# A change to a kernel

A Trainium2 kernel in raw Bass. Each change is traced through the code before it is run; then its result is given, and at the end why.

## The inputs

From the reference program:

~~~python
kernel_name = 'mk_decoder_postln_d1_seqx_r8_951b7f'
~~~

The reference program's inputs, by name, type and shape:

~~~text
x: float32 [32, 64, 256]
ctx_512: float32 [32, 64, 64]
L0_attn_Wq: float32 [256, 256]
L0_attn_Wk: float32 [256, 256]
L0_attn_Wv: float32 [256, 256]
L0_attn_Wg: float32 [256, 256]
L0_attn_Wp: float32 [256, 256]
L0_xattn_Wq: float32 [2048, 256]
L0_xattn_w_kc_q: float32 [16, 128, 192]
L0_xattn_w_kc_kv: float32 [16, 128, 64]
L0_xattn_W_qr: float32 [16, 192, 64]
L0_xattn_W_kr: float32 [16, 64, 64]
L0_xattn_Wo: float32 [256, 2048]
L0_ffn_gate_weight: float32 [32, 256]
L0_ffn_gate_up_proj: float32 [32, 192, 256]
L0_ffn_down_proj: float32 [32, 256, 96]
L0_ffn_layer_alpha: float32 []
~~~

## The kernel

This version passes the check below. Parts that the changes do not touch are left out, as marked.

~~~python
from contextlib import ExitStack
import numpy as np
import concourse.bass as bass
from concourse import mybir
F32 = mybir.dt.float32
F32R = mybir.dt.float32r
I32 = mybir.dt.int32
ALU = mybir.AluOpType
ACT = mybir.ActivationFunctionType
AX = mybir.AxisListType.X
P = 128
D = 256
KC = D // P
SEQ = 64
TOKENS = 32 * SEQ
TILES = 4
BT = TILES * P
BLOCKS = TOKENS // BT
SEQS = BT // SEQ
PAIRS = 8
# ... lines 21 to 23 left out
EXPERTS = 32
INTER = 96
TOPK = 8
TAU = 0.05
GROUP = 4
ROWS = GROUP * INTER // P
SHARE = INTER // ROWS
GROUPS = EXPERTS // GROUP
# ... lines 32 to 35 left out
def build(nc, a, out, c_dram):
    ctx = ExitStack()
    sb = lambda stack, name, shape, dt=F32: stack.enter_context(nc.sbuf_tensor(name, shape, dt))
    sem = lambda name: ctx.enter_context(nc.semaphore(name))
    x2T_all = sb(ctx, "x2T_all", [P, KC, TOKENS])
    c_all = sb(ctx, "c_all", [P, BLOCKS * TILES, EXPERTS])
    ident = sb(ctx, "ident", [P, P])
# ... lines 43 to 59 left out
    u_w = sb(att, "u_w", [P, PAIRS, D])
# ... lines 61 to 66 left out
    x1 = sb(att, "x1", [P, TILES, D])
    x2T = sb(att, "x2T", [P, KC, BT])
    gate_w = sb(att, "gate_w", [P, KC, EXPERTS])
# ... lines 70 to 73 left out
    rt = sb(att, "rt", [P, 4, TILES, EXPERTS])
# ... lines 75 to 87 left out
    ct = flat[:, 2048:3072].rearrange("p (r s) -> p r s", s=P)
# ... lines 89 to 101 left out
    cT = sb(ffn, "cT", [P, TOKENS])
# ... lines 103 to 118 left out
    def gate_up(w, kc, gu, j):
        o = (kc * 2 + gu) * GW + j * P
        return w[:, o:o + P]
    def down(w, j, m):
        o = GU + j * D + m * P
# ... lines 124 to 129 stand in the diff
    s_zero = sem("zeros_ready")
    s_aps, s_ahi, s_alo = sem("a_in_psum"), sem("a_hi_ready"), sem("a_lo_ready")
# ... lines 132 to 143 left out
    s_y, s_x1 = sem("attn_out_in_psum"), sem("x1_ready")
    s_bd, s_bdt, s_bdT = sem("kv_diagonal_ready"), sem("kvT_in_psum"), sem("kvT_ready")
    s_r1 = sem("attn_residual_ready")
    s_x1c = sem("x1_copied")
    s_th = sem("tanh_ready")
    s_x1t, s_x1hi, s_x1lo = sem("x1T_in_psum"), sem("x1T_hi_ready"), sem("x1T_lo_ready")
    s_q, s_rp, s_rope = sem("q_big_in_psum"), sem("rope_products_ready"), sem("roped_ready")
    s_qr, s_lq = sem("latent_q_in_psum"), sem("latent_q_ready")
    s_sc, s_sub, s_exp, s_nrm = sem("xscores_in_psum"), sem("shifted_ready"), sem("exp_ready"), sem("weights_ready")
    s_tp, s_at = sem("weightsT_in_psum"), sem("weightsT_ready")
    s_av, s_ct = sem("latent_ctx_in_psum"), sem("latent_ctx_ready")
    s_uo, s_r2, s_x2 = sem("xattn_out_in_psum"), sem("xattn_residual_ready"), sem("x2_ready")
    s_x2t, s_x2T = sem("x2T_in_psum"), sem("x2T_ready")
    s_lg = sem("logits_in_psum")
    s_lsub, s_lexp, s_c = sem("logits_shifted"), sem("logits_exp_ready"), sem("routing_ready")
    s_kept = sem("block_results_kept")
    s_own_v, s_kprod = sem("vector_own_steps"), sem("kv_products_ready")
    s_seqfree = sem("kv_diagonal_free")
    s_fload = [sem("even_expert_weights_loaded"), sem("odd_expert_weights_loaded")]
    s_fhi, s_flo = sem("expert_weights_hi"), sem("expert_weights_lo")
    s_ctp, s_cT, s_cdram = sem("cT_in_psum"), sem("cT_ready"), sem("cT_stored")
# ... lines 165 to 167 left out
    s_sg, s_su, s_hc = sem("silu_ready"), sem("silu_up_ready"), sem("hidden_ready")
    s_hhi, s_hlo = sem("hidden_hi_ready"), sem("hidden_lo_ready")
    s_d, s_acc = sem("down_step_done"), sem("accumulated")
    s_ft, s_res, s_out = sem("ffn_out_in_psum"), sem("result_ready"), sem("result_stored")
    class Own:
# ... lines 173 to 180 left out
        def restart(self):
            self.need()
            self.eng.sem_clear(self.s)
            self.n = 0
    def split_matmuls(pe, dst, l_hi, l_lo, r_hi, r_lo, first, last, check=False):
# ... lines 186 to 188 left out
    def rsqrt(dve, own, value, y, t):
        own.need()
        own.step(dve.tensor_scalar(y.bitcast(I32), value.bitcast(I32), -0.5, RSQRT_SEED, ALU.mult, ALU.add))
        for _ in range(4):
# ... lines 193 to 197 left out
            own.step(dve.scalar_tensor_tensor(out=y, in0=t, scalar=1.5, in1=y, op0=ALU.add, op1=ALU.mult))
    STEPS = 2 * BLOCKS * ROWS
    NB = 2 * BLOCKS
    def place(k):
        return k // (BLOCKS * ROWS) % 2, k // ROWS % BLOCKS, k % ROWS
    cols = lambda n: slice(n * BT, (n + 1) * BT)
    def over_groups(eng, body):
        body(0, True, False)
# ... lines 206 to 227 stand in the diff
            act.wait_ge(s_x2T, 4 * BLOCKS)
        else:
            act.wait_ge(s_q, 24 * BLOCKS)
            act.wait_ge(s_kept, 32 * LAST + 1)
        act.activation(y_hi[:, :, cols(n)], src, ACT.Copy).then_inc(s_yhi, 1)
    def y_lo_out(pool, n):
        src = x2T[:] if n == LAST else x2T_all[:, :, cols(n)]
        pool.wait_ge(s_yhi, n + 1)
        pool.tensor_tensor(y_lo[:, :, cols(n)], src, y_hi[:, :, cols(n)].bitcast(F32), ALU.subtract).then_inc(s_ylo, 1)
    def f_hi_out(act, w, part):
        s = slice(part * 768, (part + 1) * 768)
        act.activation(f_hi[:, w, s], f_raw[:, w, s], ACT.Copy).then_inc(s_fhi, 1)
    def f_lo_out(pool, w, g):
# ... lines 241 to 249 stand in the diff
                act.wait_ge(s_hc, base + k + 1)
                if not first or k >= 3:
                    act.wait_ge(s_d, base + k - 2)
                act.activation(h_hi[:, k % 3], hc[:, k % 2], ACT.Copy).then_inc(s_hhi, 1)
            for k in range(STEPS):
                act.wait_ge(s_g, base + k + 1)
                if not first or k >= 2:
                    act.wait_ge(s_su, base + k - 1)
# ... lines 258 to 264 stand in the diff
                if 4 <= k < 7:
                    if k == 4:
                        act.wait_ge(s_fload[1], it * 32 + 32)
                    f_hi_out(act, 1, k - 4)
                if 14 <= k < 17 and not last:
# ... lines 270 to 273 left out
            if last:
                hi(STEPS - 1)
        over_groups(act, body)
    def ffn_pool(pool):
        y_lo_out(pool, LAST)
        def body(it, first, last):
            f_lo_out(pool, 1, 2 * it + 1)
# ... lines 281 to 287 stand in the diff
        def load_c(w, g, n):
            rows = c_dram[g, :, cols(n)].unsqueeze(1).broadcast_to((GROUP, SHARE, BT))
            sp.dma_start(cb[:, w, cols(n)], rows).then_inc(s_cb[w][n], 16)
        def store_c(n):
            sp.wait_ge(s_cT, n + 1)
            sp.dma_start(c_dram.rearrange("g e t -> (g e) t")[:, cols(n)], cT[0:EXPERTS, cols(n)]).then_inc(s_cdram, 16)
            sp.wait_ge(s_cdram, 16 * n + 16)
            load_c(0, 0, n)
            load_c(1, 1, n)
        sp.wait_ge(s_qr, PAIRS * BLOCKS)
        sp.wait_ge(s_q, 24 * BLOCKS)
        sp.wait_ge(s_kept, 32 * LAST + 1)
        load(0, 0)
# ... lines 301 to 307 stand in the diff
                sp.wait_ge(s_flo, 2 * it + w + 1)
                load(w, 2 * it + w + 2)
            for w in range(2):
                for n in range(BLOCKS):
                    sp.wait_ge(s_hc, it * STEPS + w * (STEPS // 2) + ROWS * (n + 1))
                    load_c(w, 2 * it + w + 2, n)
        for n in range(BLOCKS):
# ... lines 315 to 322 stand in the diff
            y = ps[:, f:f + 2, :].rearrange("p k (t d) -> p (k t) d", d=D)
            own.need()
            if part == 0:
                dve.wait_ge(s_ft, n + 1)
                for t in range(TILES):
                    own.step(dve.bn_stats(fst[:, t, :], y[:, t]))
            elif part == 1:
# ... lines 330 to 339 left out
        def body(it, first, last):
            base = it * STEPS
# ... lines 342 to 347 left out
            def accumulate(nb):
                n = nb % BLOCKS
                if first and nb == LAST:
                    dve.wait_ge(s_kept, 32 * LAST + 17)
                dve.wait_ge(s_d, base + ROWS * (nb + 1))
                dve.wait_ge(s_acc, it * NB + nb + 1)
                dve.tensor_tensor(acc[:, :, cols(n)], acc[:, :, cols(n)], ps[:, 6:8, :], ALU.add).then_inc(s_acc, 1)
            for k in range(STEPS):
                if (k - 5) % ROWS == 0 and (not first or k >= 5):
                    accumulate((k - 5) // ROWS)
                w, n, j = place(k)
                dve.wait_ge(s_sg, base + k + 1)
                dve.wait_ge(s_up, base + k + 1)
                dve.tensor_tensor(su[:, k % 2], sg[:, k % 2], bank(2 * (k % 2) + 1), ALU.mult).then_inc(s_su, 1)
                if j == 0:
                    dve.wait_ge(s_cb[w][n], it * 16 + 16)
                dve.wait_ge(s_su, base + k + 1)
# ... lines 365 to 383 stand in the diff
                w, n, j = place(k)
                f = 2 * (k % 2)
                if k % (STEPS // 2) == 0:
                    pe.wait_ge(s_fhi, 3 * (2 * it + w) + 3)
# ... lines 388 to 395 stand in the diff
                    for kc in range(KC):
                        mm = split_matmuls(pe, bank(f + gu), gate_up(f_hi[:, w], kc, gu, j), gate_up(f_lo[:, w], kc, gu, j),
                                           y_hi[:, kc, cols(n)], y_lo[:, kc, cols(n)], kc == 0, kc == KC - 1)
                    mm.then_inc(s, 1)
            def dn(k):
# ... lines 401 to 407 stand in the diff
                    mm = split_matmuls(pe, bank(6 + m), down(f_hi[:, w], j, m), down(f_lo[:, w], j, m),
                                       h_hi[:, k % 3], h_lo[:, k % 3], j == 0, j == ROWS - 1)
# ... lines 410 to 417 stand in the diff
                        c = n * BT + t * P
                        mm = pe.transpose(ps[:, f + t // 2, (t % 2) * D + m * P:(t % 2) * D + (m + 1) * P],
                                          acc[:, m, c:c + P], ident[:])
                mm.then_inc(s_ft, 1)
            for k in range(STEPS):
# ... lines 423 to 449 stand in the diff
        def load_x(b):
            sp.dma_start(xb[:], a["x"][b]).then_inc(s_xb, 16)
        def load_kv(b):
            for h in range(2):
                sp.dma_start(kv[64 * h:64 * h + 64, :, :], a["ctx_512"][b]).then_inc(s_kv, 16)
        load_x(0)
        sp.dma_start(ident[:], a["ident"]).then_inc(s_ident, 16)
# ... lines 457 to 460 left out
        for dst, src in (
            (l_qr[0:64, :, 0, 0:96], qr[:, :, 0, 0:96]), (l_qr[0:64, :, 1, 0:96], qr[:, :, 0, 96:192]),
            (l_qr[64:128, :, 0, 96:128], qr[:, :, 1, 0:32]), (l_qr[64:128, :, 1, 96:128], qr[:, :, 1, 96:128]),
            (l_qr[64:128, :, 2, 0:64], qr[:, :, 1, 32:96]), (l_qr[64:128, :, 2, 64:128], qr[:, :, 1, 128:192]),
            (r_kr[0:64, :, 0:64], kr[:, :, 0, :]), (r_kr[64:128, :, 64:128], kr[:, :, 1, :]),
        ):
# ... lines 467 to 469 left out
        load_kv(0)
        sp.dma_start(raw_kcq, a["L0_xattn_w_kc_q"]).then_inc(s_raw1, 16)
        sp.dma_start(raw_wq, a["L0_xattn_Wq"]).then_inc(s_raw1, 16)
        sp.wait_ge(s_wlo, 4)
        sp.dma_start(raw_kv, a["L0_xattn_w_kc_kv"]).then_inc(s_raw3, 16)
        for dst, name in ((ropeq[:], "ropeq"), (rev_index[:], "rev_index"), (gate_w[:], "L0_ffn_gate_weight")):
            sp.dma_start(dst, a[name]).then_inc(s_tables, 16)
# ... lines 477 to 496 stand in the diff
        pool.memset(bd[:, :, :], 0.0).then_inc(s_zero, 1)
        pool.wait_ge(s_const, 3 * 16)
        pool.wait_ge(s_zero, 2)
        cosk = ropek[:, 0, :].unsqueeze(1).broadcast_to((P, SEQS, DC))
        def rope_kv(b):
            pool.wait_ge(s_kv, 32 * b + 32)
            for lo, src in ((0, 32), (32, 0)):
# ... lines 504 to 507 left out
        def diagonal(b):
            pool.wait_ge(s_kprod, 3 * b + 3)
            for h in range(2):
                r = slice(64 * h, 64 * h + 64)
                if h:
                    pool.wait_ge(s_bd, 2 * b + 1)
                pool.tensor_tensor(bd[r, :, 64 * h:64 * h + 64], kv[r], kt[r], ALU.add).then_inc(s_bd, 1)
            pool.wait_ge(s_bd, 2 * b + 2)
# ... lines 516 to 522 stand in the diff
                for k in range(3):
                    pool.wait_ge(s_rp, 24 * b + 3 * p + k + 1)
                    if p >= 2 and k == 0:
                        pool.wait_ge(s_qr, 8 * b + p - 1)
                    pool.tensor_tensor(roped[:, p % 2, k], prod[:, 2 * k], prod[:, 2 * k + 1], ALU.add)\
                        .then_inc(s_rope, 1)
        def cross(b, following):
            if following:
                rope_kv(b + 1)
                pool.wait_ge(s_seqfree, b + 1)
                diagonal(b + 1)
            else:
                for n in range(LAST):
                    y_lo_out(pool, n)
                    if n == 0:
                        f_lo_out(pool, 0, 0)
# ... lines 539 to 541 left out
    def _(act):
        def squares(b):
            act.wait_ge(s_xb, 16 * b + 16)
            for t in range(TILES):
                act.activation(xn[:, t], xb[:, t], ACT.Square, accum_out=ss[:, t:t + 1]).then_inc(s_ss, 1)
        def xT_hi_out(b, m, s_in, s_done):
            act.wait_ge(s_in, 2 * b + m + 1)
            act.activation(xT_hi[:, m], bank((6, 7)[m]), ACT.Copy).then_inc(s_done, 1)
# ... lines 550 to 555 stand in the diff
                .then_inc(s_bdT, 1)
        def a_hi_out(k):
            p, kc = k // KC, k % KC
            act.wait_ge(s_aps, k + 1)
            act.activation(a_hi[:, kc, p, :], ps[:, k % 4, 0:384], ACT.Copy).then_inc(s_ahi, 1)
        def linear(b):
            squares(b)
# ... lines 563 to 576 left out
            for p in range(PAIRS):
                act.wait_ge(s_ups, p + 1)
                act.activation(u_w[:, p, :], ps[:, 4 + p % 2, 0:D], ACT.Copy).then_inc(s_u, 1)
            xT_hi_out(b, 0, s_x1t, s_x1hi)
            xT_hi_out(b, 1, s_x1t, s_x1hi)
            for k in range(12, 16):
# ... lines 583 to 592 stand in the diff
                act.activation(rt[:, 1], rt[:, 0], ACT.Exp).then_inc(s_lexp, 1)
# ... lines 594 to 599 stand in the diff
                act.wait_ge(s_sub, 4 * b + t + 1)
                act.activation(e[:, t % 2], e[:, t % 2], ACT.Exp).then_inc(s_exp, 1)
            def turned(t):
                act.wait_ge(s_tp, 4 * b + t + 1)
                act.activation(at[:, t % 2], ps[:, 2:4, :].rearrange("p k (r s) -> p (k r) s", s=P), ACT.Copy)\
                    .then_inc(s_at, 1)
            def context(t):
                for h in range(2):
# ... lines 608 to 676 stand in the diff
        bc = lambda x, n: x.unsqueeze(2).broadcast_to((P, x.shape[1], n))
        def norm_rows(src, t0, n, s_done):
            for t in range(t0, t0 + n):
                own.step(dve.bn_stats(stats[:, t, :], src[:, t]))
# ... lines 681 to 691 left out
        def rms(b):
            dve.wait_ge(s_ss, 4 * b + 4)
            own.need()
            own.step(dve.tensor_scalar(nt[:, 0], ss, 1.0 / D, RMS_EPS, ALU.mult, ALU.add))
            rsqrt(dve, own, nt[:, 0], nt[:, 1], nt[:, 2])
            own.need()
            for t in range(TILES):
                dve.tensor_scalar(xn[:, t], xb[:, t], nt[:, 1, t:t + 1], None, ALU.mult).then_inc(s_xn, 1)
# ... lines 700 to 729 left out
        def linear(b):
# ... lines 731 to 758 left out
            own.restart()
        t64 = lambda ap: ap.rearrange("p (s n) -> p s n", n=SEQ)
        def times(dst, src, table, r=slice(0, P), o=slice(0, P)):
# ... lines 762 to 770 stand in the diff
                        dve.wait_ge(s_rope, 24 * b + 3 * p - 2 + k)
                    if k < 2:
                        dve.wait_ge(s_q, 24 * b + 3 * p + 2)
                        times(2 * k, f + k, 2 * k)
                        times(2 * k + 1, f + 1 - k, 2 * k + 1).then_inc(s_rp, 1)
                    else:
                        dve.wait_ge(s_q, 24 * b + 3 * p + 3)
# ... lines 778 to 787 stand in the diff
            if t == 0:
                dve.wait_ge(s_rope, 24 * b + 24)
            if t >= 2:
                dve.wait_ge(s_tp, 4 * b + t - 1)
            sc = ps[:, 0:2, :].rearrange("p k (h l) -> p (k h) l", l=SEQ)
            own.need()
            own.step(dve.tensor_reduce(mx[:, t % 2], sc, AX, ALU.max))
            own.need()
            dve.tensor_tensor(heads(e[:, t % 2]), sc, bc(mx[:, t % 2], SEQ), ALU.subtract).then_inc(s_sub, 1)
        def normalise(b, t):
            dve.wait_ge(s_exp, 4 * b + t + 1)
            own.need()
            own.step(dve.tensor_reduce(sm[:, 0], heads(e[:, t % 2]), AX, ALU.add))
            own.need()
# ... lines 802 to 812 stand in the diff
        r0, r1, r2, r3 = (rt[:, k] for k in range(4))
        row = lambda k: rs[:, k, :]
        rb = lambda k: bc(row(k), EXPERTS)
        def tt(o, x, y, op):
            own.need()
            own.step(dve.tensor_tensor(o, x, y, op))
# ... lines 819 to 826 stand in the diff
            dve.tensor_tensor(r0, lg, rb(0), ALU.subtract).then_inc(s_lsub, 1)
        def route(b, part):
            if part == 0:
                dve.wait_ge(s_lexp, b + 1)
                red(row(1), r1, ALU.add)
# ... lines 832 to 861 left out
            else:
# ... lines 863 to 874 left out
                dve.wait_ge(s_kept, 32 * b + 1)
                dve.tensor_tensor(r3, r2, rb(2), ALU.mult).then_inc(s_c, 1)
# ... lines 877 to 922 stand in the diff
            for t in range(TILES):
                pe.wait_ge(s_in, 4 * b + t + 1)
                mm = pe.transpose(ps[:, 6 + m, t * P:(t + 1) * P], xn[:, t, m * P:(m + 1) * P], ident[:])
            mm.then_inc(s_done, 1)
        def projection(b, i):
# ... lines 928 to 932 left out
            if w == 2:
                for t in (2 * m, 2 * m + 1):
                    s = slice(t * P, (t + 1) * P)
                    for kc in range(KC):
                        mm = split_matmuls(pe, ps[:, 6 + m, (t % 2) * D:(t % 2 + 1) * D], xT_hi[:, kc, s],
                                           xT_lo[:, kc, s], w_hi[:, w, kc, :], w_lo[:, w, kc, :],
                                           kc == 0, kc == KC - 1)
            else:
                s = slice(m * P, (m + 1) * P)
                for kc in range(KC):
                    mm = split_matmuls(pe, bank(6 + m), w_hi[:, w, kc, s], w_lo[:, w, kc, s], xT_hi[:, kc, :],
                                       xT_lo[:, kc, :], kc == 0, kc == KC - 1)
            mm.then_inc(s_pj, 1)
        def self_scores(b):
            pe.wait_ge(s_th, 8 * b + 7)
            for t in range(TILES):
                s = slice(t * P, (t + 1) * P)
                for kc in range(KC):
                    mm = pe.matmul(ps[:, 6, s], kT[:, kc, s], qT[:, kc, s], start=kc == 0, stop=kc == KC - 1)
            mm.then_inc(s_st, 1)
        def self_context(b, m):
            if m == 0:
                pe.wait_ge(s_th, 8 * b + 8)
                pe.wait_ge(s_pa, 6 * b + 6)
                pe.wait_ge(s_sm, b + 1)
            for t in range(TILES):
                s = slice(t * P, (t + 1) * P)
                mm = pe.matmul(ps[:, 7 - m, s], v[:, t, m * P:(m + 1) * P], st[:, s], start=True, stop=True)
            mm.then_inc(s_ot, 1)
        def attn_out(b, i):
            pe.wait_ge(s_og, 2 * b + 2)
            for t in (2 * i, 2 * i + 1):
                for kc in range(KC):
                    mm = pe.matmul(ps[:, 7 - i, (t % 2) * D:(t % 2 + 1) * D], gT[:, kc, t * P:(t + 1) * P],
                                   wp[:, kc, :], start=kc == 0, stop=kc == KC - 1)
            mm.then_inc(s_y, 1)
        def turn_kv(b, i):
            pe.wait_ge(s_bd, 2 * b + 2)
            pe.wait_ge(s_x1lo, 2 * b + i + 1)
            for q in range(4 * i, 4 * i + 4):
                mm = pe.transpose(ps[:, 6 + i, (q % 4) * P:(q % 4 + 1) * P], bd[:, q, :], ident[:])
            mm.then_inc(s_bdt, 1)
        def fold_m():
            pe.wait_ge(s_raw2, 8 * 16)
            for p in range(PAIRS):
                if p >= 2:
                    pe.wait_ge(s_m, p - 1)
                for t in range(3):
                    mm = pe.matmul(ps[:, 4 + p % 2, t * P:(t + 1) * P], l_qr[:, p, t, :], r_kr[:, p, :],
                                   start=True, stop=True)
                mm.then_inc(s_mps, 1)
        def fold_a(k0, k1):
            pe.wait_ge(s_raw1, 32)
            for k in range(k0, k1):
                p, kc = k // KC, k % KC
# ... lines 988 to 998 left out
        def fold_u():
            pe.wait_ge(s_raw3, 32)
            pe.wait_ge(s_m, PAIRS)
            for p in range(PAIRS):
                if p >= 2:
                    pe.wait_ge(s_u, p - 1)
                for h in range(2):
# ... lines 1006 to 1011 stand in the diff
            turn_x(b, 1, s_xn, s_xt)
            pe.wait_ge(s_wlo, 4)
            projection(b, 0)
            projection(b, 1)
            fold_m()
            for i in range(2, 8):
                projection(b, i)
# ... lines 1019 to 1028 left out
            turn_x(b, 0, s_x1, s_x1t)
            turn_x(b, 1, s_x1, s_x1t)
            fold_a(12, 16)
            turn_kv(b, 0)
            turn_kv(b, 1)
            pe.wait_ge(s_u, PAIRS)
# ... lines 1035 to 1044 stand in the diff
                    pe.wait_ge(s_rope, 24 * b + 3 * p + k + 1)
                    mm = pe.matmul(bank(6 + p % 2), m_w[:, p, k * P:(k + 1) * P], roped[:, p % 2, k, :],
# ... lines 1047 to 1055 stand in the diff
                    s = slice(k * P, (k + 1) * P)
                    for kc in range(KC):
# ... lines 1058 to 1063 stand in the diff
        def cross(b, following):
            n = b + 1
            def scores(t):
                pe.wait_ge(s_rp, 24 * b + 24)
                if t >= 1:
                    pe.wait_ge(s_sub, 4 * b + t)
                for p in range(PAIRS):
                    if t == 0:
                        pe.wait_ge(s_lq, 8 * b + p + 1)
                    for h in range(2):
                        mm = pe.matmul(ps[64 * h:64 * h + 64, p // 4, (p % 4) * P:(p % 4 + 1) * P],
                                       lq[:, p, t * P + 64 * h:t * P + 64 * h + 64], bdT[:, 2 * t + h, :],
                                       start=True, stop=True)
                mm.then_inc(s_sc, 1)
            def turn(t):
                pe.wait_ge(s_nrm, 4 * b + t + 1)
                for p in range(PAIRS):
                    mm = pe.transpose(ps[:, 2 + p // 4, (p % 4) * P:(p % 4 + 1) * P], e[:, t % 2, p * P:(p + 1) * P],
                                      ident[:])
# ... lines 1083 to 1173 stand in the diff
    c = {"ident": np.eye(P, dtype=f)}
    j, i = np.arange(P)[:, None], np.arange(P)[None, :]
# ... lines 1176 to 1223 left out
~~~

## The check

Each version is built for the chip and then run in the instruction-level simulator with its race detector on. The run must end, and the outputs must be finite and agree with the reference within bounds. A version can fail by a data race, a semaphore race, a deadlock, NaN or inf, wrong values, a read of memory that it has not written, or a refusal by the build. The simulator fills memory that was never written with NaN and refuses most reads of bytes that still belong to an earlier tile. The race detector takes semaphore waits and drains, with what follows from them, as order. Queue order serves between TensorE's matmuls and transposes, except in the row-tile case below; on another engine it does not order a compute instruction's write after an earlier compute instruction's read, whatever the distance. It also counts as data races, when nothing orders them, two engines on one PSUM bank and 32-partition quadrant, reads included; two matmuls from different row tiles of one tiling mode into one bank and quadrant; and two Pool instructions in which different Q7 cores both read or both write the same 16 partitions, the cores being counted from each operand's start partition. A wait on an engine's compute instruction covers its earlier compute instructions. Most reads of SBUF or PSUM bytes last written under another tensor's name are refused, padding included.

## Change 1, to the kernel above

~~~diff
--- before.py
+++ after.py
@@ -124,6 +124,8 @@
         return w[:, o:o + P]
     ps = ctx.enter_context(nc.psum_tensor("ps", [P, 8, 512], F32))
     bank = lambda i: ps[:, i, :]
+    LOGITS = ps[:, 7, KC * P:KC * P + TILES * EXPERTS]
+    LAST_LOGITS = ps[:, 4, 0:TILES * EXPERTS]
     s_ident, s_tables = sem("ident_loaded"), sem("tables_loaded")
     s_const, s_raw0, s_raw1, s_raw2, s_raw3 = map(sem, ("const_loaded", "raw_w_loaded", "raw_a_loaded", "raw_m_loaded", "raw_u_loaded"))
     s_whi, s_wlo = sem("w_hi_ready"), sem("w_lo_ready")
@@ -206,22 +208,20 @@
         with eng.Fori(0, GROUPS // 2 - 2) as i:
             body(i + 1, False, False)
         body(GROUPS // 2 - 1, False, True)
+    C_BANKS = (6, 7, 5, 4)
     def turn_c(pe, n):
         if n == LAST:
             pe.wait_ge(s_c, BLOCKS)
-            pe.wait_ge(s_r2, 4 * BLOCKS)
         else:
             pe.wait_ge(s_kept, 32 * LAST + 1)
-            if n >= 2:
-                pe.wait_ge(s_cT, n - 1)
         for t in range(TILES):
             src = rt[:, 3, t, :] if n == LAST else c_all[:, TILES * n + t, :]
-            mm = pe.transpose(ps[0:EXPERTS, (6, 7, 6, 4)[n], t * P:(t + 1) * P], src, ident[:])
+            mm = pe.transpose(ps[0:EXPERTS, C_BANKS[n], t * P:(t + 1) * P], src, ident[:])
         mm.then_inc(s_ctp, 1)
     def cT_out(act, n):
         act.wait_ge(s_q, 24 * BLOCKS)
         act.wait_ge(s_ctp, n + 1)
-        act.activation(cT[0:EXPERTS, cols(n)], ps[0:EXPERTS, (6, 7, 6, 4)[n], :], ACT.Copy).then_inc(s_cT, 1)
+        act.activation(cT[0:EXPERTS, cols(n)], ps[0:EXPERTS, C_BANKS[n], :], ACT.Copy).then_inc(s_cT, 1)
     def y_hi_out(act, n):
         src = x2T[:] if n == LAST else x2T_all[:, :, cols(n)]
         if n == LAST:
@@ -241,9 +241,8 @@
         pool.wait_ge(s_fhi, g * 3 + 3)
         pool.tensor_tensor(f_lo[:, w], f_raw[:, w], f_hi[:, w].bitcast(F32), ALU.subtract).then_inc(s_flo, 1)
     TURN_C = 7
-    def ffn_scalar(act):
-        act.wait_ge(s_lsub, BLOCKS)
-        act.activation(rt[:, 1], rt[:, 0], ACT.Exp).then_inc(s_lexp, 1)
+    X2_STEP, LOGITS_STEP, ROUTE_STEP = 0, 1, 2
+    def ffn_scalar(act, x2T_out):
         def body(it, first, last):
             base = it * STEPS
             def hi(k):
@@ -258,7 +257,12 @@
                 act.activation(sg[:, k % 2], bank(2 * (k % 2)), ACT.Silu).then_inc(s_sg, 1)
                 if not first or k >= 1:
                     hi(k - 1)
-                if first and k == 1:
+                if first and k == X2_STEP:
+                    x2T_out(LAST, 3, 7)
+                if first and k == LOGITS_STEP:
+                    act.wait_ge(s_lsub, BLOCKS)
+                    act.activation(rt[:, 1], rt[:, 0], ACT.Exp).then_inc(s_lexp, 1)
+                if first and k == 3:
                     y_hi_out(act, LAST)
                 if first and k == TURN_C:
                     cT_out(act, LAST)
@@ -281,7 +285,7 @@
             if not last:
                 f_lo_out(pool, 0, 2 * it + 2)
         over_groups(pool, body)
-    def ffn_sync(sp, keep):
+    def ffn_sync(sp, keep_x2):
         def load(w, g):
             sp.dma_start(f_raw[:, w, 0:GU], a["L0_ffn_gate_up_proj"][g]).then_inc(s_fload[w], 16)
             sp.dma_start(f_raw[:, w, GU:], a["L0_ffn_down_proj"][g]).then_inc(s_fload[w], 16)
@@ -301,7 +305,7 @@
         load(1, 1)
         for n in range(LAST):
             store_c(n)
-        keep(LAST)
+        keep_x2(LAST)
         store_c(LAST)
         with sp.Fori(0, GROUPS // 2 - 1) as it:
             for w in range(2):
@@ -315,8 +319,9 @@
             sp.wait_ge(s_res, TILES * (n + 1))
             sp.dma_start(out[n], res[:, n]).then_inc(s_out, 16)
         sp.wait_ge(s_out, 16 * BLOCKS)
-    FINAL_BANKS = (4, 4, 4, 0)
-    def ffn_vector(dve, own, route):
+    FINAL_BANKS = (4, 4, 0, 2)
+    FINAL_STEP = 19
+    def ffn_vector(dve, own, shift_logits, route):
         dve.sem_inc(s_acc, 1)
         def final_norm(n, part):
             f = FINAL_BANKS[n]
@@ -365,19 +370,22 @@
                 dve.tensor_tensor(hc[:, k % 2], su[:, k % 2], cb[:, w, cols(n)], ALU.mult).then_inc(s_hc, 1)
                 if not first or k >= 1:
                     lo(k - 1)
-                if first and k < 3:
-                    route(LAST, k)
-                if last and 19 <= k:
-                    final_norm((k - 19) // 3, (k - 19) % 3)
+                if first and k == LOGITS_STEP:
+                    shift_logits(LAST, LAST_LOGITS)
+                if first and 0 <= k - ROUTE_STEP < 3:
+                    route(LAST, k - ROUTE_STEP)
+                if last and FINAL_STEP < k:
+                    final_norm((k - FINAL_STEP - 1) // 3, (k - FINAL_STEP - 1) % 3)
             if last:
                 lo(STEPS - 1)
+                accumulate(NB - 1)
+                final_norm(1, 1)
                 final_norm(1, 2)
-                accumulate(NB - 1)
                 for n in (2, 3):
                     for part in range(3):
                         final_norm(n, part)
         over_groups(dve, body)
-    def ffn_tensor(pe):
+    def ffn_tensor(pe, turn_x2, logits):
         def body(it, first, last):
             base = it * STEPS
             def up(k):
@@ -388,8 +396,10 @@
                     pe.wait_ge(s_flo, 2 * it + w + 1)
                 if first and j == 0 and k < BLOCKS * ROWS:
                     pe.wait_ge(s_ylo, n + 1)
+                if first and k == 0:
+                    pe.wait_ge(s_sub, 4 * BLOCKS)
                 if first and k == 1:
-                    pe.wait_ge(s_lsub, BLOCKS)
+                    pe.wait_ge(s_at, 4 * BLOCKS)
                 if not first or k >= 2:
                     pe.wait_ge(s_su, base + k - 1)
                 for gu, s in ((0, s_g), (1, s_up)):
@@ -401,7 +411,8 @@
                 w, n, j = place(k)
                 pe.wait_ge(s_hlo, base + k + 1)
                 if first and k == 0:
-                    pe.wait_ge(s_cT, LAST)
+                    pe.wait_ge(s_r2, 4 * BLOCKS)
+                    pe.wait_ge(s_x2T, 4 * BLOCKS)
                 if j == 0:
                     pe.wait_ge(s_acc, it * NB + k // ROWS + 1)
                 for m in range(KC):
@@ -410,8 +421,10 @@
                 mm.then_inc(s_d, 1)
             def turn_out(n):
                 pe.wait_ge(s_acc, GROUPS * BLOCKS - BLOCKS + n + 2)
-                if 1 <= n < LAST:
-                    pe.wait_ge(s_res, TILES * n)
+                if n == 1:
+                    pe.wait_ge(s_res, TILES)
+                if n >= 2:
+                    pe.wait_ge(s_su, GROUPS * BLOCKS * ROWS + n - LAST)
                 f = FINAL_BANKS[n]
                 for t in range(TILES):
                     for m in range(KC):
@@ -423,27 +436,33 @@
                 up(k)
                 if not first or k >= 2:
                     dn(k - 2)
+                if first and k == X2_STEP:
+                    pe.wait_ge(s_x2T, 4 * BLOCKS - 1)
+                    turn_x2(LAST, 3, 7)
+                if first and k == LOGITS_STEP:
+                    logits(LAST, LAST_LOGITS)
                 if first and k == TURN_C:
                     turn_c(pe, LAST)
-                if last and k == 18:
+                if last and k == FINAL_STEP:
                     turn_out(0)
-                if last and k == 21:
+                if last and k == FINAL_STEP + 3:
                     turn_out(1)
             if last:
                 dn(STEPS - 2)
+                turn_out(2)
                 dn(STEPS - 1)
-                turn_out(2)
-                pe.wait_ge(s_su, base + STEPS)
                 turn_out(3)
         over_groups(pe, body)
     block = ctx.enter_context(nc.Block())
     LAST = BLOCKS - 1
     def over_blocks(eng, linear, pairs, cross):
         linear(0)
-        pairs(0, False)
-        with eng.Fori(0, LAST) as b:
+        pairs(0, False, True)
+        with eng.Fori(0, LAST - 1) as b:
             cross(b, True)
-            pairs(b + 1, True)
+            pairs(b + 1, True, True)
+        cross(LAST - 1, True)
+        pairs(LAST, True, False)
         cross(LAST, False)
     @block.sync
     def _(sp):
@@ -477,20 +496,28 @@
         sp.dma_start(alpha[:], a["L0_ffn_layer_alpha"].broadcast_to((P, 1))).then_inc(s_tables, 16)
         sp.wait_ge(s_mps, PAIRS)
         sp.dma_start(raw_wo, a["L0_xattn_Wo"]).then_inc(s_raw3, 16)
-        def keep(b):
+        def keep_x2(b):
             sp.wait_ge(s_x2T, 4 * b + 4)
             sp.dma_start(x2T_all[:, :, bass.ts(b, BT)], x2T[:]).then_inc(s_kept, 16)
-            if b is LAST:
-                return
+        def keep_c(b):
             sp.wait_ge(s_c, b + 1)
             sp.dma_start(c_all[:, bass.ts(b, TILES), :], rt[:, 3, :, :]).then_inc(s_kept, 16)
-        with sp.Fori(0, LAST) as b:
+        def next_kv(b):
+            sp.wait_ge(s_bd, 2 * b + 2)
+            load_kv(b + 1)
+        def next_x(b):
             sp.wait_ge(s_r1, 2 * b + 2)
             load_x(b + 1)
-            sp.wait_ge(s_bd, 2 * b + 2)
-            load_kv(b + 1)
-            keep(b)
-        ffn_sync(sp, keep)
+        next_x(0)
+        with sp.Fori(0, LAST - 1) as b:
+            next_kv(b)
+            keep_x2(b)
+            next_x(b + 1)
+            keep_c(b)
+        next_kv(LAST - 1)
+        keep_x2(LAST - 1)
+        keep_c(LAST - 1)
+        ffn_sync(sp, keep_x2)
     @block.gpsimd
     def _(pool):
         pool.memset(x2f, 0.0).then_inc(s_zero, 1)
@@ -516,7 +543,7 @@
         def linear(b):
             rope_kv(b)
             diagonal(b)
-        def pairs(b, later):
+        def pairs(b, later, following):
             if later:
                 pool.wait_ge(s_uo, 4 * b)
             for p in range(PAIRS):
@@ -550,6 +577,12 @@
         def tanh(b, i):
             act.wait_ge(s_pj, 8 * b + i + 1)
             act.activation(qkgv[:, (0, 1, 2, 3, 6, 7, 4, 5)[i]], bank(6 + i % 2), ACT.Tanh, scale=0.5).then_inc(s_th, 1)
+        def x2T_out(b, t, f):
+            act.wait_ge(s_x2t, 4 * b + t + 1)
+            if t == 0:
+                act.wait_ge(s_kept, 32 * b + 1)
+            act.activation(x2T[:, :, t * P:(t + 1) * P],
+                           ps[:, f, 0:KC * P].rearrange("p (c s) -> p c s", c=KC), ACT.Copy).then_inc(s_x2T, 1)
         def bdT_out(b, i):
             act.wait_ge(s_bdt, 2 * b + i + 1)
             act.activation(bdT[:, 4 * i:4 * i + 4, :].rearrange("p s n -> p (s n)"), bank(6 + i), ACT.Copy)\
@@ -583,10 +616,10 @@
                 a_hi_out(k)
             bdT_out(b, 0)
             bdT_out(b, 1)
-        def pairs(b, later):
+        def pairs(b, later, following):
             act.wait_ge(s_x1, 4 * b + 4)
             if later:
-                act.wait_ge(s_x2t, 4 * b)
+                x2T_out(b - 1, 3, 7)
             act.activation(x1[:], xn[:], ACT.Copy).then_inc(s_x1c, 1)
             if later:
                 act.wait_ge(s_lsub, b)
@@ -594,6 +627,9 @@
             for p in range(PAIRS):
                 act.wait_ge(s_qr, 8 * b + p + 1)
                 act.activation(lq[:, p], bank(6 + p % 2), ACT.Copy).then_inc(s_lq, 1)
+                if following and p == 1:
+                    act.wait_ge(s_x1c, b + 1)
+                    squares(b + 1)
         def cross(b, following):
             n = b + 1
             def expo(t):
@@ -608,69 +644,64 @@
                     act.wait_ge(s_av, 8 * b + 2 * t + h + 1)
                     act.activation(ct[:, :, 64 * h:64 * h + 64], bank(4 + h).rearrange("p (r s) -> p r s", s=SEQ),
                                    ACT.Copy).then_inc(s_ct, 1)
-            def x2T_out(t):
-                act.wait_ge(s_x2t, 4 * b + t + 1)
-                if t == 0:
-                    act.wait_ge(s_kept, 32 * b + 1)
-                act.activation(x2T[:, :, t * P:(t + 1) * P],
-                               ps[:, 5, 0:KC * P].rearrange("p (c s) -> p c s", c=KC), ACT.Copy).then_inc(s_x2T, 1)
+            xout = lambda t: x2T_out(b, t, 5 if following else 7)
             if following:
-                act.wait_ge(s_x1c, n)
-                squares(n)
                 xT_hi_out(n, 0, s_xt, s_xthi)
                 xT_hi_out(n, 1, s_xt, s_xthi)
-            expo(0)
-            if following:
+                expo(0)
                 tanh(n, 0)
+                expo(1)
                 tanh(n, 1)
-            expo(1)
-            turned(0)
-            if following:
+                turned(0)
                 tanh(n, 2)
-            context(0)
-            if not following:
-                cT_out(act, 0)
-                cT_out(act, 1)
+                context(0)
+                tanh(n, 3)
+                expo(2)
+                tanh(n, 4)
+                turned(1)
+                tanh(n, 5)
+                context(1)
+                tanh(n, 6)
+                expo(3)
+                xout(0)
+                tanh(n, 7)
+                turned(2)
+                context(2)
+                xout(1)
+                turned(3)
+                context(3)
+                xout(2)
+                xT_hi_out(n, 0, s_x1t, s_x1hi)
+                xT_hi_out(n, 1, s_x1t, s_x1hi)
+                bdT_out(n, 0)
+                bdT_out(n, 1)
+            else:
+                expo(0)
+                expo(1)
+                for m in range(LAST):
+                    cT_out(act, m)
+                turned(0)
+                context(0)
                 y_hi_out(act, 0)
+                expo(2)
+                turned(1)
+                context(1)
                 act.wait_ge(s_fload[0], 32)
                 f_hi_out(act, 0, 0)
-            if following:
-                tanh(n, 3)
-                tanh(n, 4)
-                tanh(n, 5)
-            expo(2)
-            turned(1)
-            x2T_out(0)
-            if following:
-                tanh(n, 6)
-            context(1)
-            if following:
-                tanh(n, 7)
-            else:
-                cT_out(act, 2)
+                expo(3)
+                xout(0)
+                turned(2)
                 f_hi_out(act, 0, 1)
-            turned(2)
-            x2T_out(1)
-            if not following:
+                context(2)
                 f_hi_out(act, 0, 2)
-            expo(3)
-            context(2)
-            if not following:
+                xout(1)
+                turned(3)
                 y_hi_out(act, 1)
-            turned(3)
-            x2T_out(2)
-            context(3)
-            if not following:
+                context(3)
+                xout(2)
                 y_hi_out(act, 2)
-            if following:
-                xT_hi_out(n, 0, s_x1t, s_x1hi)
-                xT_hi_out(n, 1, s_x1t, s_x1hi)
-            x2T_out(3)
-            if following:
-                bdT_out(n, 0)
-                bdT_out(n, 1)
         over_blocks(act, linear, pairs, cross)
-        ffn_scalar(act)
+        ffn_scalar(act, x2T_out)
     @block.vector
     def _(dve):
         own = Own(dve, s_own_v)
@@ -762,9 +793,11 @@
             return dve.tensor_tensor(
                 t64(prod[o, dst, :]), t64(ps[r, src, :]),
                 ropeq[r, table, :].unsqueeze(1).broadcast_to((r.stop - r.start, SEQS, SEQ)), ALU.mult)
-        def pairs(b, later):
+        def pairs(b, later, following):
             own.need()
             for p in range(PAIRS):
+                if following and p == 6:
+                    rms(b + 1)
                 f = 3 * (p % 2)
                 for k in range(3):
                     if p >= 1:
@@ -778,10 +811,11 @@
                         times(4, f + 2, 4)
                         times(5, f + 2, 5, slice(64, 128), slice(0, 64))
                         times(5, f + 2, 5, slice(0, 64), slice(64, 128)).then_inc(s_rp, 1)
-                if later and p < 3:
-                    route(b - 1, p)
-            if later:
-                own.restart()
+                if later and p == 0:
+                    shift_logits(b - 1, LOGITS)
+                if later and 1 <= p < 4:
+                    route(b - 1, p - 1)
+            own.restart()
         heads = lambda ap: ap.rearrange("p (h l) -> p h l", l=SEQ)
         def shift(b, t):
             dve.wait_ge(s_sc, 4 * b + t + 1)
@@ -802,11 +836,12 @@
             own.step(dve.reciprocal(sm[:, 1], sm[:, 0]))
             own.need()
             dve.tensor_tensor(heads(e[:, t % 2]), heads(e[:, t % 2]), bc(sm[:, 1], SEQ), ALU.mult).then_inc(s_nrm, 1)
-        def residual2(b, t):
+        def residual2(b, t, f):
             dve.wait_ge(s_uo, 4 * b + t + 1)
             if t == 0:
                 dve.wait_ge(s_x1c, b + 1)
-            dve.tensor_tensor(x1[:, t], ps[:, 4, 0:D], x1[:, t], ALU.add).then_inc(s_r2, 1)
+            dve.tensor_tensor(x1[:, t], ps[:, f, 0:D], x1[:, t], ALU.add).then_inc(s_r2, 1)
+        def norm2(b, t):
             dve.wait_ge(s_r2, 4 * b + t + 1)
             own.need()
             norm_rows(x1, t, 1, s_x2)
@@ -819,8 +854,8 @@
         def red(o, x, op):
             own.need()
             own.step(dve.tensor_reduce(o, x, AX, op))
-        def shift_logits(b):
-            lg = ps[:, 3, 0:TILES * EXPERTS].rearrange("p (t x) -> p t x", x=EXPERTS)
+        def shift_logits(b, place):
+            lg = place.rearrange("p (t x) -> p t x", x=EXPERTS)
             dve.wait_ge(s_lg, b + 1)
             red(row(0), lg, ALU.max)
             own.need()
@@ -877,46 +912,57 @@
         def cross(b, following):
             n = b + 1
             if following:
-                rms(n)
-            shift(b, 0)
-            if following:
+                shift(b, 0)
                 xT_lo_out(n, 0, s_xthi, s_xtlo)
                 xT_lo_out(n, 1, s_xthi, s_xtlo)
-            normalise(b, 0)
-            shift(b, 1)
-            if following:
+                shift(b, 1)
+                normalise(b, 0)
                 silu(n, 0)
                 silu(n, 1)
-            normalise(b, 1)
-            if following:
+                normalise(b, 1)
                 silu(n, 2)
                 silu(n, 3)
-            residual2(b, 0)
-            shift(b, 2)
-            if following:
+                shift(b, 2)
                 silu(n, 4)
+                residual2(b, 0, 4)
+                normalise(b, 2)
                 silu(n, 5)
-            normalise(b, 2)
-            residual2(b, 1)
-            shift(b, 3)
-            if following:
+                norm2(b, 0)
+                shift(b, 3)
+                residual2(b, 1, 4)
+                normalise(b, 3)
                 masked(n)
-            normalise(b, 3)
-            if following:
+                norm2(b, 1)
                 gated(n, 0)
                 gated(n, 1)
-            residual2(b, 2)
-            if following:
                 residual1(n, 0)
                 residual1(n, 1)
+                residual2(b, 2, 4)
                 norm1(n)
-            residual2(b, 3)
-            if following:
                 xT_lo_out(n, 0, s_x1hi, s_x1lo)
                 xT_lo_out(n, 1, s_x1hi, s_x1lo)
-            shift_logits(b)
+                norm2(b, 2)
+                residual2(b, 3, 4)
+                norm2(b, 3)
+            else:
+                shift(b, 0)
+                shift(b, 1)
+                normalise(b, 0)
+                normalise(b, 1)
+                shift(b, 2)
+                residual2(b, 0, 6)
+                normalise(b, 2)
+                norm2(b, 0)
+                shift(b, 3)
+                residual2(b, 1, 6)
+                normalise(b, 3)
+                norm2(b, 1)
+                residual2(b, 2, 6)
+                norm2(b, 2)
+                residual2(b, 3, 6)
+                norm2(b, 3)
         over_blocks(dve, linear, pairs, cross)
-        ffn_vector(dve, own, route)
+        ffn_vector(dve, own, shift_logits, route)
     @block.tensor
     def _(pe):
         def turn_x(b, m, s_in, s_done):
@@ -1006,6 +1052,18 @@
                     mm = pe.matmul(ps[64 * h:64 * h + 64, 4 + p % 2, 0:D], raw_kv[:, 2 * p + h, :],
                                    raw_wo[:, 2 * p + h, :], start=True, stop=True)
                 mm.then_inc(s_ups, 1)
+        def turn_x2(b, t, f):
+            pe.wait_ge(s_x2, 4 * b + t + 1)
+            for m in range(KC):
+                mm = pe.transpose(ps[:, f, m * P:(m + 1) * P], x1[:, t, m * P:(m + 1) * P], ident[:])
+            mm.then_inc(s_x2t, 1)
+        def logits(b, place):
+            pe.wait_ge(s_x2T, 4 * b + 4)
+            for t in range(TILES):
+                for kc in range(KC):
+                    mm = pe.matmul(place[:, t * EXPERTS:(t + 1) * EXPERTS], x2T[:, kc, t * P:(t + 1) * P],
+                                   gate_w[:, kc, :], start=kc == 0, stop=kc == KC - 1)
+            mm.then_inc(s_lg, 1)
         def linear(b):
             pe.wait_ge(s_ident, 16)
             turn_x(b, 0, s_xn, s_xt)
@@ -1035,10 +1093,12 @@
             pe.wait_ge(s_alo, PAIRS * KC)
             pe.wait_ge(s_tables, 4 * 16)
             pe.sem_inc(s_kept, 1)
-        def pairs(b, later):
+        def pairs(b, later, following):
             def latent_q(p):
                 if p == 0:
                     pe.wait_ge(s_bdT, 2 * b + 2)
+                if p == 1 and later:
+                    pe.wait_ge(s_lsub, b)
                 if p >= 2:
                     pe.wait_ge(s_lq, 8 * b + p - 1)
                 for k in range(3):
@@ -1047,9 +1107,12 @@
                                    start=k == 0, stop=k == 2)
                 mm.then_inc(s_qr, 1)
             pe.wait_ge(s_x1lo, 2 * b + 2)
-            if later:
-                pe.wait_ge(s_lsub, b)
             for p in range(PAIRS):
+                if later and p == 1:
+                    pe.wait_ge(s_bdT, 2 * b + 2)
+                    turn_x2(b - 1, 3, 7)
+                    pe.wait_ge(s_r2, 4 * b)
+                    pe.wait_ge(s_x2T, 4 * b - 1)
                 if p >= 2:
                     pe.wait_ge(s_rp, 24 * b + 3 * p - 3)
                 for k in range(3):
@@ -1058,6 +1121,8 @@
                         mm = split_matmuls(pe, bank(3 * (p % 2) + k), a_hi[:, kc, p, s], a_lo[:, kc, p, s],
                                            xT_hi[:, kc, :], xT_lo[:, kc, :], kc == 0, kc == KC - 1)
                     mm.then_inc(s_q, 1)
+                if later and p == 1:
+                    logits(b - 1, LOGITS)
                 if p >= 1:
                     latent_q(p - 1)
             latent_q(PAIRS - 1)
@@ -1083,91 +1148,96 @@
                 mm.then_inc(s_tp, 1)
             def context(t):
                 pe.wait_ge(s_at, 4 * b + t + 1)
-                if t >= 1:
+                if following and t >= 1:
                     pe.wait_ge(s_r2, 4 * b + t)
+                if not following and t == 0:
+                    pe.wait_ge(s_cT, LAST)
                 for h in range(2):
-                    if t >= 1 and h == 1:
-                        pe.wait_ge(s_x2T, 4 * b + t)
+                    if following and t >= 2 and h == 1:
+                        pe.wait_ge(s_x2T, 4 * b + t - 1)
+                    if not following and t >= 1:
+                        pe.wait_ge(s_ct, 8 * b + 2 * t)
                     pe.matmul(bank(4 + h), bd[:, 2 * t + h, :], at[:, t % 2, :, 64 * h:64 * h + 64],
                               start=True, stop=True).then_inc(s_av, 1)
             def project(t):
+                f = 4 if following else 6
                 pe.wait_ge(s_ct, 8 * b + 2 * t + 2)
+                if not following and t >= 1:
+                    pe.wait_ge(s_r2, 4 * b + t)
                 for p in range(PAIRS):
-                    mm = pe.matmul(ps[:, 4, 0:D], ct[:, p, :], u_w[:, p, :], start=p == 0, stop=p == PAIRS - 1)
+                    mm = pe.matmul(ps[:, f, 0:D], ct[:, p, :], u_w[:, p, :], start=p == 0, stop=p == PAIRS - 1)
                 mm.then_inc(s_uo, 1)
-            def turn_x2(t):
-                pe.wait_ge(s_x2, 4 * b + t + 1)
-                for m in range(KC):
-                    mm = pe.transpose(ps[:, 5, m * P:(m + 1) * P], x1[:, t, m * P:(m + 1) * P], ident[:])
-                mm.then_inc(s_x2t, 1)
-            scores(0)
+            def xout(t):
+                if following:
+                    pe.wait_ge(s_ct, 8 * b + 2 * min(t + 2, 4))
+                elif t >= 1:
+                    pe.wait_ge(s_x2T, 4 * b + t)
+                turn_x2(b, t, 5 if following else 7)
             if following:
+                scores(0)
                 turn_x(n, 0, s_xn, s_xt)
                 turn_x(n, 1, s_xn, s_xt)
-            scores(1)
-            if following:
+                scores(1)
                 projection(n, 0)
                 projection(n, 1)
+                turn(0)
+                projection(n, 2)
+                context(0)
+                projection(n, 3)
+                scores(2)
+                projection(n, 4)
+                turn(1)
+                project(0)
+                projection(n, 5)
+                context(1)
+                projection(n, 6)
+                scores(3)
+                xout(0)
+                projection(n, 7)
+                turn(2)
+                project(1)
+                self_scores(n)
+                context(2)
+                xout(1)
+                self_context(n, 0)
+                self_context(n, 1)
+                turn(3)
+                attn_out(n, 0)
+                attn_out(n, 1)
+                project(2)
+                context(3)
+                pe.drain().then_inc(s_seqfree, 1)
+                project(3)
+                xout(2)
+                turn_x(n, 0, s_x1, s_x1t)
+                turn_x(n, 1, s_x1, s_x1t)
+                turn_kv(n, 0)
+                turn_kv(n, 1)
             else:
+                scores(0)
                 turn_c(pe, 0)
                 turn_c(pe, 1)
-            turn(0)
-            if following:
-                projection(n, 2)
-            context(0)
-            if following:
-                projection(n, 3)
-            project(0)
-            scores(2)
-            if following:
-                projection(n, 4)
-                projection(n, 5)
-            turn(1)
-            turn_x2(0)
-            if following:
-                projection(n, 6)
-            context(1)
-            if following:
-                projection(n, 7)
-            project(1)
-            scores(3)
-            if following:
-                self_scores(n)
-            else:
+                scores(1)
                 turn_c(pe, 2)
-            turn(2)
-            turn_x2(1)
-            if following:
-                self_context(n, 0)
-            context(2)
-            if following:
-                self_context(n, 1)
-            project(2)
-            if following:
-                attn_out(n, 0)
-            turn(3)
-            turn_x2(2)
-            if following:
-                attn_out(n, 1)
-            context(3)
-            pe.drain().then_inc(s_seqfree, 1)
-            project(3)
-            if following:
-                turn_x(n, 0, s_x1, s_x1t)
-                turn_x(n, 1, s_x1, s_x1t)
-            turn_x2(3)
-            if following:
-                turn_kv(n, 0)
-                turn_kv(n, 1)
-            pe.wait_ge(s_x2T, 4 * b + 4)
-            pe.wait_ge(s_at, 4 * b + 4)
-            for t in range(TILES):
-                for kc in range(KC):
-                    mm = pe.matmul(ps[:, 3, t * EXPERTS:(t + 1) * EXPERTS], x2T[:, kc, t * P:(t + 1) * P],
-                                   gate_w[:, kc, :], start=kc == 0, stop=kc == KC - 1)
-            mm.then_inc(s_lg, 1)
+                turn(0)
+                context(0)
+                scores(2)
+                turn(1)
+                project(0)
+                context(1)
+                scores(3)
+                xout(0)
+                turn(2)
+                project(1)
+                context(2)
+                xout(1)
+                turn(3)
+                project(2)
+                context(3)
+                xout(2)
+                project(3)
         over_blocks(pe, linear, pairs, cross)
-        ffn_tensor(pe)
+        ffn_tensor(pe, turn_x2, logits)
     ctx.close()
 def _constants():
     f = np.float32
~~~

### Trace

**Step 1. Hunks in order.**
1. New names `LOGITS` (bank 7, columns 256:384) and `LAST_LOGITS` (bank 4, columns 0:128).
2. `turn_c`/`cT_out` use `C_BANKS = (6, 7, 5, 4)`. The `s_r2` and `s_cT` waits in `turn_c` go.
3. `ffn_scalar`: last `x2T_out(LAST, 3, 7)` at k=0, logits Exp at k=1, `y_hi_out(LAST)` at k=3.
4. `ffn_sync`: `keep` becomes `keep_x2`.
5. `ffn_vector`: `FINAL_BANKS = (4, 4, 0, 2)`, `FINAL_STEP`, `shift_logits` at k=1, route at k=2..4, final norms moved.
6. `ffn_tensor`: new waits on `s_sub`, `s_at`, `s_r2`, `s_x2T`; `turn_x2` and `logits` in steps 0 and 1; turn_out moved.
7. `over_blocks`: last loop trip peeled, a `following` flag for pairs.
8. Sync: `keep` split in two, `next_x` and `next_kv` separated.
9. Pool `pairs` takes the flag.
10. Scalar: `x2T_out(b, t, f)` hoisted; tile 3 moves to the next `pairs`; `squares(b + 1)` goes into `pairs`; `cross` order rewritten.
11. Vector: `rms(b + 1)` in `pairs` at p=6, logits shift at p=0, route at p=1..3, restart always; `residual2` split from `norm2`; `cross` reordered.
12. Tensor: `turn_x2` and `logits` hoisted; `pairs` and `cross` reordered.

**Step 2. Sync queue.** BLOCKS is 2048/512 = 4, LAST is 3. `next_x(0)` waits `s_r1` ≥ 2, which residual1 of block 0 gives in `linear(0)`. Trip b=0: `next_kv(0)`, `keep_x2(0)` on `s_x2T` ≥ 4, `next_x(1)` on `s_r1` ≥ 4, `keep_c(0)` on `s_c` ≥ 1. Trip b=1 does the same for block 1, and the three calls after the loop finish block 2. Each x load is issued once: 1, 2 and 3. `s_kept` is raised to 1 by TensorE in `linear(0)` and gains 32 for each of blocks 0 to 2. `x2T_out(b, 0, ...)` waits `32 * b + 1`, so both stores of block b-1 have landed before a store of block b can be issued.

**Step 3. `squares`/`rms` inside `pairs`.** Could ACT overwrite `xn` before x1 is copied? `act.wait_ge(s_x1c, b + 1)` precedes `squares(b + 1)`, and rms waits `s_ss`. At b=0 the input comes from `next_x(0)`. At b=1 it comes from `next_x(1)`, behind `keep_x2(0)`; that needs `s_x2T` = 4, produced by the first ACT step of `pairs(1)`, ahead of squares. No loop there.

**Step 4. `pairs(1)` on bank 7.** PE does p=0 in banks 0-2. At p=1 it waits `s_bdT` 4, transposes x1 tile 3 to bank 7, waits `s_r2` 4 and `s_x2T` 3, and fills banks 3-5. `logits` waits `s_x2T` 4, hence ACT has finished reading bank 7. `latent_q(1)` writes bank 7 only after `s_lsub` ≥ 1. Vector reaches `shift_logits` after its p=0 products, which need only `s_q` up to 24+3. These close by the quoted waits, provided `pairs(1)` is reached.

**Step 5. Banks 4 and 5 in `cross(0, True)`.** `xout(0)` waits `s_ct` ≥ 4, so both context(1) copies are out of banks 4 and 5. `context(2)`, h=1, waits `s_x2T` ≥ 1; `context(3)`, h=1, waits ≥ 2. `project(t)` is followed by `context(t+1)` only after `s_r2` ≥ t+1. The `ct` buffer is overwritten by ACT only after `s_av` of the next context, which PE issues behind the previous project.

**Step 6. Progress through `cross(0, True)`, first part (b=0, n=1).** PE: scores(0), turn_x twice, scores(1), projections 0 and 1, turn(0). Vector: shift(0), two lo parts, shift(1), normalise(0). ACT has expo(0), tanh 0, expo(1), tanh 1, turned(0). shift(2) needs `s_tp` ≥ 1 and scores(2), available. residual2(0) needs project(0), behind turn(1), which needs normalise(1), issued earlier on Vector. norm2(0) precedes shift(3), and scores(3) precedes `xout(0)` on PE. masked needs self_scores, which stands behind project(1) and needs `s_th` 15. That is met by tanh(1, 6), before expo(3) on ACT. The order advances up to here.

**Step 7. Middle part.** norm2(1) follows masked on Vector, and PE `xout(1)` follows context(2), which needs `s_r2` 2, given before masked. self_context, attn_out and both residual1 steps then run. residual2(2) needs `s_uo` 3 from project(2), issued after `attn_out(n, 1)`. context(3) then has `s_r2` 3 and `s_x2T` 2. ACT runs turned(3) and context(3), and arrives at `xout(2)`.

**Step 8. Tail of the same call.** Can tile 2 of the x2 transpose run? The three queues read:

- Vector: `residual2(b, 2, 4)`, `norm1(n)`, `xT_lo_out(n, 0, s_x1hi, s_x1lo)`, `xT_lo_out(n, 1, ...)`, `norm2(b, 2)`.
- PE: `project(3)`, `xout(2)`, `turn_x(n, 0, s_x1, s_x1t)`.
- ACT: `context(3)`, `xout(2)`, `xT_hi_out(n, 0, s_x1t, s_x1hi)`.

PE `xout(2)` enters `turn_x2(0, 2, 5)`, whose first line is `pe.wait_ge(s_x2, 4 * b + t + 1)`, that is `s_x2` ≥ 3. Increments of `s_x2` come from `norm_rows(x1, t, 1, s_x2)` in `norm2`; so far norm2(0) and norm2(1) have run, giving 2. The third is `norm2(b, 2)`, behind the two `xT_lo_out` calls on Vector.

Those calls subtract the hi part held in `xT_hi`, with `s_x1hi` as their input semaphore. For n=1 that count has to pass 2, block 0's total. It is raised only by ACT `xT_hi_out(1, 0, s_x1t, s_x1hi)`, which waits `s_x1t` ≥ 3. PE's `turn_x(1, 0, s_x1, s_x1t)` supplies that, and it stands after `xout(2)` in PE's own stream.

The ring is: PE `xout(2)` waits for Vector `norm2(0, 2)`; Vector is stopped in `xT_lo_out(1, 0)` waiting for `s_x1hi`; ACT cannot give it without `s_x1t`; PE cannot issue that transpose while its own stream stands at `s_x2` ≥ 3. ACT is stopped separately at `xout(2)` on `s_x2t` ≥ 3, also before its `xT_hi_out`.

**Step 9. Can anything break the ring?** The body of `xT_lo_out` is left out. Its third argument is the semaphore `xT_hi_out` raises as `s_done`, and the value it computes requires that result, so its wait rests on the printed call. Extra counts of `s_x2` would be needed otherwise. The old code waited the same `4 * b + t + 1`, one count per tile, and each tile's transpose consumed its own result. In the old order residual2(2), norm included, stood before `norm1(n)`; splitting it moved the norm past the lo parts. Each engine issues its stream in order, so later independent work cannot overtake.

**Step 10. Remaining places.** In `cross(3, False)`, norm2 follows residual2 with no lo parts between, and turn_c's banks 6, 7 and 5 are covered by `pe.wait_ge(s_cT, LAST)` before context(0). In the FFN, banks 0-1 at k=0 are guarded by `s_sub` and banks 2-3 at k=1 by `s_at`. Nothing there is reached before the stop.

**Step 11. Forecast.** The ring in step 8 is met in the first `cross(0, True)`, on every schedule, before any output is written. The moved bank uses checked in steps 4, 5 and 10 have their waits. The expected result is a deadlock among TensorE, VectorE and ScalarE.

Verdict before the run: it deadlocks (chance of passing: 3 in 100).

### Result

The version deadlocked.

~~~text
DeadlockException: Deadlock detected!
simulate(): machine quiescent with 33 timeline(s) still parked — deadlock:
  core 0 I-2133: parked on SemWait { wait: SyncWait { sync_type: semaphore, id: 141, ant_name: Some("x1T_hi_ready"), wait_mode: sem_ge_reg, wait_value: None, wait_reg: Some("DVE_tmp_1914") }, receive_overhead_ns: 7 }
  core 0 I-396: parked on SemWait { wait: SyncWait { sync_type: semaphore, id: 144, ant_name: Some("rope_products_ready"), wait_mode: sem_ge_reg, wait_value: None, wait_reg: Some("Pool_tmp_393") }, receive_overhead_ns: 35 }
  core 0 I-4946: parked on SemWait { wait: SyncWait { sync_type: semaphore, id: 158, ant_name: Some("x2_ready"), wait_mode: sem_ge_reg, wait_value: None, wait_reg: Some("PE_tmp_4812") }, receive_overhead_ns: 29 }
[cut]
~~~

## Trying a fix

Step 8 of the trace found this ring. The message shows two of its members: VectorE parked on `x1T_hi_ready` (I-2133) and TensorE on `x2_ready` (I-4946). Pool's wait on `rope_products_ready` is downstream, and the remaining waits are cut. `norm2(b, 2)` must precede the two lo calls.

~~~diff
--- before.py
+++ after.py
@@ -936,11 +936,11 @@
                 gated(n, 0)
                 gated(n, 1)
+                residual2(b, 2, 4)
+                norm2(b, 2)
                 residual1(n, 0)
                 residual1(n, 1)
-                residual2(b, 2, 4)
                 norm1(n)
                 xT_lo_out(n, 0, s_x1hi, s_x1lo)
                 xT_lo_out(n, 1, s_x1hi, s_x1lo)
-                norm2(b, 2)
                 residual2(b, 3, 4)
                 norm2(b, 3)
~~~

`project(2)` needs neither `residual1` nor `norm1`, so the third `s_x2` count arrives and `xout(2)` lets `turn_x` follow. Placing the pair ahead of `residual1` restores the old order, in which a likely `s_r1` wait in `norm1` covers reads of shared statistics. The main risk is a fault hidden until now: `x1` and `gate_w` are now read during the first FFN steps, and the left-out allocations may overlap FFN buffers. Other waits recounted through the FFN tail hold, so a pass is somewhat likelier. Chance of passing: 66 in 100.

The patched version passed the check.

The run confirms that the ring was the fault and that no second one stood behind it; the patched version was not run on a chip. The patch cures it and adds no wait. It gives up a part of the reordering: `residual1` now follows `project(2)` through `residual2(b, 2, 4)`. "must precede" is too strong: with `turn_x` moved ahead of `xout(2)` on TensorE and the `xT_hi_out` calls moved ahead of `xout(2)` on ScalarE, the lo calls would not wait for `norm2(b, 2)`. One of the two moves alone would leave a ring, through the other engine. The `s_r1` wait in `norm1` was guessed from left-out lines.

## Why change 1 failed

The rule follows from the code: a wait holds back everything later in its stream, and each count here has one producer. Before the change, `residual2(b, 2)` held its own norm and stood ahead of `norm1(n)`, so the third count of `s_x2` depended on no `s_x1hi` count of block 1. The Trainium skill's page on debugging hangs names unsatisfiable semaphore waits as a cause of hangs, so a chip would hang too (not run).

The trace in hindsight. Step 8 decided it, and its ring holds. Steps 8 and 9 inferred the wait inside `xT_lo_out` from its printed call, as the body is left out; the message confirms it. Step 2 placed residual1 of block 0 in `linear(0)` on left-out lines. Steps 4 and 10, and parts of steps 2 and 3, lay beyond the stop in the failing run; the patched version keeps those lines and passed.

To carry over. When a step is split and its signalling half is moved later on one queue, list what now stands before it, and check that none of it waits, through other queues, for work placed behind the wait on that signal.
